# A change to a kernel

A Trainium2 kernel in Tile for eight cores. Each change is traced through the code before it is run; then its result is given, and at the end why.

## The inputs

From the reference program:

~~~python
kernel_name = 'mk_macaron_d1_jaxref_r8_c119d0'
~~~

The reference program's inputs, by name, type and shape, before any split over the cores:

~~~text
L0_attn_hidden_states: bfloat16 [4, 512, 256]
L0_attn_wq_a: bfloat16 [256, 64]
L0_attn_q_a_norm_w: bfloat16 [64]
L0_attn_wq_b: bfloat16 [64, 2048]
L0_attn_wkv_a: bfloat16 [256, 128]
L0_attn_kv_a_norm_w: bfloat16 [64]
L0_attn_wkv_b: bfloat16 [64, 2048]
L0_attn_wo: bfloat16 [1024, 256]
L0_ffn_gate_kernel: bfloat16 [256, 8]
L0_ffn_w0_kernel: bfloat16 [8, 256, 512]
L0_ffn_w1_kernel: bfloat16 [8, 256, 512]
L0_ffn_wo_kernel: bfloat16 [8, 512, 256]
~~~

## The kernel

This version passes the check below. Parts that the changes do not touch are left out, as marked.

~~~python
import contextlib
import functools
import math
import ml_dtypes
import numpy as np
import concourse.bass as bass
from concourse import mybir
from concourse.libnrt import (
    PhysicalAddress,
    get_dma_mask_from_physical,
    logical_to_physical_core_id,
)
P = 128
BF = mybir.dt.bfloat16
F32 = mybir.dt.float32
I32 = mybir.dt.int32
ACT = mybir.ActivationFunctionType
ALU = mybir.AluOpType
NE, EMB, MLP, NH, T = 8, 256, 512, 16, 256
NP = NH // 2
SCALE = 128 ** -0.5
KVW = 512 + 130
CAP = 64
ALL = [list(range(8))]
def input_shard_spec():
    return {"L0_attn_hidden_states": (("core_a", "core_b"), "hbm", None)}
def _rope_tables():
    dim, seq, base, factor, orig = 64, 512, 10000.0, 40.0, 512
    def mscale(scale, m):
        return 1.0 if scale <= 1 else 0.1 * m * math.log(scale) + 1.0
    ex = np.arange(0, dim, 2, dtype=np.float64) / dim
    extra = 1.0 / base**ex
    inter = 1.0 / (factor * base**ex)
    def corr(n):
        return dim * math.log(orig / (n * 2 * math.pi)) / (2 * math.log(base))
    low = max(math.floor(corr(32.0)), 0)
    high = min(math.ceil(corr(1.0)), dim - 1)
    if low == high:
        high = high + 0.001
    ramp = np.clip((np.arange(dim // 2, dtype=np.float64) - low) / (high - low), 0.0, 1.0)
    mask = 1.0 - ramp
    inv = inter * (1.0 - mask) + extra * mask
    fr = np.outer(np.arange(seq, dtype=np.float64), inv)
    emb = np.concatenate([fr, fr], axis=-1)
    msc = mscale(factor, 0.707) / mscale(factor, 0.0)
    return (np.cos(emb) * msc).astype(np.float32), (np.sin(emb) * msc).astype(np.float32)
@functools.cache
def _phys(logical, node):
    return logical_to_physical_core_id(logical, node, trn_type="TRN2")
def kernel(tc, ins, outs):
    nc = tc.nc
    V, S, G, PE, SP = nc.vector, nc.scalar, nc.gpsimd, nc.tensor, nc.sync
    ET = mybir.EngineType
# ... lines 54 to 79 left out
    ):
        peer = ap_.tile([P, KVW], BF, name="peer")
        gat = ap_.tile([P, 8, 2, EMB], BF, name="gat")
        dwarm = wp.tile([P, 512], BF, name="dwarm")
# ... lines 84 to 89 left out
        x_sb = ap_.tile([P, 2, EMB], BF, name="x_sb")
        cst = wp.tile([P, 320], BF, name="cst")
        idb, tri, iota = cst[:, 0:128], cst[:, 128:256], cst[:, 256:320]
        SP.dma_start(out=x_sb[:, 0, :], in_=x_in[0, 0:P])
        wg16 = wp.tile([P, 2, NE], BF, name="wg16")
        S.dma_start(out=x_sb[:, 1, :], in_=x_in[0, P:T])
        S.dma_start(out=cst[:], in_=cst_d[:, :])
        wgf = wp.tile([P, 2, 2, NE], F32, name="wgf")
        ones = wp.tile([P, P], BF, name="ones")
        idf = wp.tile([P, P], F32, name="idf")
        G.memset(ones[:], 1.0)
        w0 = [wp.tile([P, 2, MLP], BF, name=f"w0_{e}") for e in range(NE)]
        w1 = [wp.tile([P, 2, MLP], BF, name=f"w1_{e}") for e in range(NE)]
        wo = [wp.tile([P, 4, EMB], BF, name=f"wo_{e}") for e in range(NE)]
        def load_expert(e):
            SP.dma_start(out=w0[e][:], in_=ins["L0_ffn_w0_kernel"][e].rearrange("(k p) m -> p k m", p=P))
            SP.dma_start(out=w1[e][:], in_=ins["L0_ffn_w1_kernel"][e].rearrange("(k p) m -> p k m", p=P))
            SP.dma_start(out=wo[e][:], in_=ins["L0_ffn_wo_kernel"][e].rearrange("(k p) m -> p k m", p=P))
        wqn = wp.tile([64, NH, 64], BF, name="wqn")
        wqp = wp.tile([64, NH, 64], BF, name="wqp")
        wkn = wp.tile([64, NH, 64], BF, name="wkn")
        wvn = wp.tile([64, NH, 64], BF, name="wvn")
        wao = wp.tile([P, NP, EMB], BF, name="wao")
        wa = wp.tile([P, 2, 256], BF, name="wa")
        nw = wp.tile([P, 2], BF, name="nw")
        ktab = wp.tile([P, 2, 2, 64], F32, name="ktab")
        qtab = wp.tile([P, 2, T], F32, name="qtab")
# ... lines 117 to 131 left out
        SP.dma_start(out=nw[0:64, 1:2], in_=ins["L0_attn_kv_a_norm_w"][:].unsqueeze(1))
        SP.dma_start(out=nw[64:128, 1:2], in_=ins["L0_attn_kv_a_norm_w"][:].unsqueeze(1))
        SP.dma_start(out=ktab[:], in_=ktab_d[bass.ds(half, 1)].rearrange("o p t c d -> (o p) t c d"))
        SP.dma_start(out=qtab[:], in_=qtab_d[bass.ds(half, 1)].rearrange("o p c d -> (o p) c d"))
        SP.dma_start(out=wao[:], in_=ins["L0_attn_wo"].rearrange("(q r) n -> r q n", r=P))
        mhalf = wp.tile([P, 2], F32, name="mhalf")
        eps5 = wp.tile([P, 1], F32, name="eps5")
        dum = wp.tile([P, 8], F32, name="dum")
        kc = wp.tile([P, 2], BF, name="kc")
        G.memset(kc[:, 0:1], 4.0)
        G.memset(kc[:, 1:2], 128.0)
        G.memset(mhalf[:], -0.5)
        V.memset(dum[:], 0.0)
        def table(func, dep):
            S.activation(out=dum[0:1, 0:1], in_=dep, func=func)
        def rsqrt_pool(dst, var, eps):
            ve = wk.tile(list(var.shape), F32, name="ve")
            V.tensor_scalar(out=ve[:], in0=var, scalar1=eps, scalar2=None, op0=ALU.add)
            G.tensor_tensor(out=dst, in0=ve[:], in1=mhalf[:, 0:var.shape[1]], op=ALU.pow)
        def rsqrt_act(dst, var, eps):
            ln = wk.tile(list(var.shape), F32, name="lnv")
            S.activation(out=ln[:], in_=var, func=ACT.Ln, bias=eps[:])
            S.activation(out=dst, in_=ln[:], func=ACT.Exp, scale=-0.5)
        def warm(n, cols=512):
            t = ps.tile([P, 512], F32, name="h")
            for _ in range(n):
                PE.matmul(out=t[:, 0:cols], lhsT=dwarm[:, 0:128], rhs=dwarm[:, 0:cols], start=True, stop=True)
        def ln_stats(src):
            st = wk.tile([P, 6], F32, name="bnst")
            mv = wk.tile([P, 2], F32, name="mv")
            V.bn_stats(out=st[:], in_=src)
            V.bn_aggr(out=mv[:], in_=st[:])
            return mv
        fsl = ap_.tile([P, 2, T], BF, name="fsl")
        fit = ap_.tile([P, 4, T], BF, name="fit")
        fs = ap_.tile([P, 32], F32, name="fs")
        class Ffn:
            def __init__(self, src, tag, final):
                self.src, self.tag, self.final = src, tag, final
                self.acc = [src[:, t, :] for t in range(2)]
                def pair(shape, dt, name):
                    return [ap_.tile(shape, dt, name=f"{name}{tag}{t}") for t in range(2)]
                self.xTT = ap_.tile([P, 2, 2, P], BF, name="xT" + tag)
# ... lines 175 to 183 left out
                self.itp = [ap_.tile([P, 4, P], BF, name=f"itp{e}") if final is not None and tag == "b" else None for e in range(NE)]
                self.yp[0] = [wk.tile([P, EMB], BF, name=f"yp{t}") for t in range(2)]
                for t in range(2):
                    G.memset(self.yp[0][t][64 * t:64 * t + 64], 0.0)
            def stats(self, t):
                mv = ln_stats(self.src[:, t, :])
                rstd = wk.tile([P, 2], F32, name="rstd")
                rsqrt_pool(rstd[:, 0:1], mv[:, 1:2], 1e-5)
                self.mv[t] = mv, rstd
            def rhalf(self, t):
                rstd = self.mv[t][1]
                G.tensor_scalar(out=rstd[:, 1:2], in0=rstd[:, 0:1], scalar1=-0.5, scalar2=None, op0=ALU.mult)
            def norm(self, t):
                mv, rstd = self.mv[t]
                V.tensor_scalar(out=self.xh[t][:], in0=self.src[:, t, :], scalar1=mv[:, 0:1], scalar2=rstd[:, 0:1],
                                op0=ALU.subtract, op1=ALU.mult)
            def flip(self, t, cp=None, big=False):
                pT = ps.tile([P, 2, P], BF, name="h") if big else pm.tile([P, 2, P], BF, name="m")
                for k in range(2):
                    PE.transpose(out=pT[:, k, :], in_=self.xh[t][:, k * P:(k + 1) * P], identity=idb)
                (cp or V.tensor_copy)(out=self.xT[t], in_=pT[:])
            def gate_t(self, t, cp):
                pT = pm.tile([P, 2, P], self.src.dtype, name="m")
                for k in range(2):
                    PE.transpose(out=pT[:, k, :], in_=self.src[:, t, k * P:(k + 1) * P], identity=idb if self.src.dtype == BF else idf[:])
                cp(out=self.gT[t][:], in_=pT[:])
            def gate_mm(self, t):
                lgp = self.gt[t] = pm.tile([P, NE], F32, name="m")
                for k in range(2):
                    PE.matmul(out=lgp[:], lhsT=self.gT[t][:, k, :], rhs=wgf[:, t, k, :], start=(k == 0), stop=(k == 1))
            def gate_a(self, t):
                m8 = wk.tile([P, 8], F32, name="m8")
                V.max(out=m8[:], in_=self.gt[t][:])
                self.gt[t] = self.gt[t], m8
            def gate_b(self, t, th=True):
                lg, m8 = self.gt[t]
                V.tensor_scalar(out=self.mkb[t][:], in0=lg[:], scalar1=m8[:, 1:2], scalar2=0.25, op0=ALU.is_ge, op1=ALU.mult)
                self.lgm = getattr(self, "lgm", {})
                lgs = wk.tile([P, NE], F32, name="lgs")
                V.tensor_copy(out=lgs[:], in_=lg[:])
                self.lgm[t] = lgs, m8
                if th:
                    self.gate_th(t)
            def gate_th(self, t):
                lg, m8 = self.lgm[t]
                rstd = self.mv[t][1]
                nb = wk.tile([P, 1], F32, name="nb")
                V.tensor_scalar(out=nb[:], in0=m8[:, 0:1], scalar1=m8[:, 1:2], scalar2=rstd[:, 1:2], op0=ALU.add, op1=ALU.mult)
                self.th[t] = wk.tile([P, NE], F32, name="th")
                S.activation(out=self.th[t][:], in_=lg[:], func=ACT.Tanh, bias=nb[:], scale=rstd[:, 0:1])
            def gate_p(self, t):
                pos = pm.tile([P, NE], F32, name="m")
                PE.matmul(out=pos[:], lhsT=tri, rhs=self.mkb[t][:], start=True, stop=True)
                self.gt[t] = pos
            def gate_c(self, t):
                pos = self.gt[t]
                pm_ = wk.tile([P, NE], BF, name="posm")
                V.scalar_tensor_tensor(out=pm_[:], in0=self.mkb[t][:], scalar=-128.0, in1=pos[:], op0=ALU.mult, op1=ALU.add)
                self.gt[t] = pm_
            def gate_w(self, t):
                V.scalar_tensor_tensor(out=self.cw[t][:], in0=self.th[t][:], scalar=1.0, in1=self.mkb[t][:], op0=ALU.add, op1=ALU.mult)
            def gate_d(self, t):
                V.tensor_tensor(out=self.oh[t][:], in0=iota.unsqueeze(1).to_broadcast([P, NE, CAP]),
                                in1=self.gt[t][:].unsqueeze(2).to_broadcast([P, NE, CAP]), op=ALU.is_equal)
            def gate_e(self, t):
                G.tensor_tensor(out=self.ohw[t][:], in0=self.oh[t][:],
                                in1=self.cw[t][:].unsqueeze(2).to_broadcast([P, NE, CAP]), op=ALU.mult)
            def flip_oh(self, t):
                pT = pm.tile([P, 4, P], BF, name="m")
                for p in range(4):
                    PE.transpose(out=pT[:, p, :], in_=self.ohw[t][:, 2 * p:2 * p + 2, :].rearrange("p a b -> p (a b)"), identity=idb)
                V.tensor_copy(out=self.ohwT[t][:], in_=pT[:])
            def _hid(self, key, e, rhs, mid=None):
                for w, wt in enumerate((w0[e], w1[e])):
                    hp = ps.tile([P, 4, P], F32, name="h")
# ... lines 259 to 262 left out
                    if w == 0:
                        sl = self.sl = wk.tile([P, 4, P], BF, name="sl")
# ... lines 265 to 267 left out
                self.h1[key] = hp, sl
            def hid(self, e, t, mid=None):
                self._hid((e, t), e, lambda k: self.xT[t][:, k, :], mid)
            def mul(self, *key):
                hp, sl = self.h1.pop(key)
                it = self.its[key] = wk.tile([P, 4, P], BF, name="it")
                V.tensor_tensor(out=it[:], in0=hp[:], in1=sl[:], op=ALU.mult)
            def proj(self, *key):
                it = self.its.pop(key)
                if key not in self.ys:
                    self.ys[key] = pm.tile([P, EMB], F32, name="m")
                y = self.ys[key]
                for m in range(4):
                    PE.matmul(out=y[:], lhsT=it[:, m, :], rhs=wo[key[0]][:, m, :], start=(m == 0), stop=(m == 3))
            def add(self, e, t):
                y = self.ys.pop((e, t))
                dst = wk.tile([P, EMB], F32, name="accs")
                col = e ^ t
                V.scalar_tensor_tensor(out=dst[:], in0=y[:], scalar=self.cw[t][:, col:col + 1], in1=self.acc[t],
                                       op0=ALU.mult, op1=ALU.add)
                self.acc[t] = dst[:]
            def gather(self, p):
                xg = pm.tile([P, 2, 2, P], F32, name="m")
                first = 1 if p == 0 else 0
                for t in range(2):
                    for k in range(2):
                        for i in range(first, 2):
                            off = (i ^ t) * CAP
                            PE.matmul(out=xg[:, i, k, off:off + CAP], lhsT=self.xh[t][:, k * P:(k + 1) * P],
                                      rhs=self.oh[t][:, 2 * p + (i ^ t), :], start=True, stop=True)
                x = self.xg[p] = wk.tile([P, 2, 2, P], BF, name="xgs")
                S.copy(out=x[:, first:2], in_=xg[:, first:2])
            def shid(self, e):
                p, i = e // 2, e % 2
                self._hid((e,), e, lambda k: self.xg[p][:, i, k, :])
            def gatherh(self, p, t):
                xg = pm.tile([P, 2, 2, CAP], F32, name="m")
                first = 1 if p == 0 else 0
                for k in range(2):
                    for i in range(first, 2):
                        PE.matmul(out=xg[:, i, k, :], lhsT=self.xh[t][:, k * P:(k + 1) * P],
                                  rhs=self.oh[t][:, 2 * p + (i ^ t), :], start=True, stop=True)
                x = self.xg[p, t] = wk.tile([P, 2, 2, CAP], BF, name="xgh")
                S.copy(out=x[:, first:2], in_=xg[:, first:2])
            def flowh(self, e, t):
                p, i = e // 2, e % 2
                hp = ps.tile([P, 2, 4, CAP], F32, name="h")
                for w, wt in enumerate((w0[e], w1[e])):
                    for m in range(4):
                        for k in range(2):
                            PE.matmul(out=hp[:, w, m, :], lhsT=wt[:, k, m * P:(m + 1) * P], rhs=self.xg[p, t][:, i, k, :],
                                      start=(k == 0), stop=(k == 1))
                sl = wk.tile([P, 4, CAP], BF, name="slh")
                S.activation(out=sl[:], in_=hp[:, 0], func=ACT.Silu)
                self.h1[e, t, "h"] = hp, sl
            def mulh(self, e, t):
                hp, sl = self.h1.pop((e, t, "h"))
                if (e,) not in self.its:
                    self.its[e,] = self.itp[e]
                off = (e % 2 ^ t) * CAP
                V.tensor_tensor(out=self.its[e,][:, :, off:off + CAP], in0=hp[:, 1], in1=sl[:], op=ALU.mult)
            def yout(self, e):
                p, i = e // 2, e % 2
                y = self.ys.pop((e,))
                if i == 0:
                    self.yp[p] = [wk.tile([P, EMB], BF, name=f"yp{t}") for t in range(2)]
                yp = self.yp[p]
                cp = S.copy if e == 7 or self.tag == "b" else V.tensor_copy
                cp(out=yp[1 - i][64:128], in_=y[64:128])
                cp(out=yp[i][0:64], in_=y[0:64])
            def scatter(self, p):
                if p == 0:
                    self.sx = pm.tile([P, 2, EMB], F32, name="m")
                for t in range(2):
                    PE.matmul(out=self.sx[:, t, :], lhsT=self.ohwT[t][:, p, :], rhs=self.yp[p][t][:],
                              start=(p == 0 and t == 0), stop=(p == 3), skip_group_check=True)
            def finish(self, t):
                V.tensor_tensor(out=self.final[:, t, :], in0=self.sx[:, t, :], in1=self.acc[t], op=ALU.add)
            def flag(self, bad=None):
                fl = pm.tile([1, 48], F32, name="m")
                n = 14
                for lo, t, c0, c1 in ((0, 0, 1, 8), (7, 1, 2, 8), (13, 1, 0, 1)):
                    PE.matmul(out=fl[:, lo:lo + c1 - c0], lhsT=kc[:, 0:1], rhs=self.mkb[t][:, c0:c1], start=True, stop=True)
                if bad is not None:
                    n = 46
                    PE.matmul(out=fl[:, 14:46], lhsT=kc[:, 1:2], rhs=bad, start=True, stop=True)
                fi = ap_.tile([1, 1], I32, name="flag" + self.tag)
                V.tensor_reduce(out=fi[:], in_=fl[:, 0:n], axis=mybir.AxisListType.X, op=ALU.max)
                return fi
            def dense(self, experts, clear, hp=None):
                hp = hp or [[ps.tile([P, 2, T], F32, name="h") for _ in range(2)] for _ in range(2)]
                for e in experts:
                    for w, wt in enumerate((w0[e], w1[e])):
                        for m in range(4):
                            for k in range(2):
                                PE.matmul(out=hp[m // 2][w][:, m % 2, :].rearrange("p (t c) -> p t c", t=2),
                                          lhsT=wt[:, k, m * P:(m + 1) * P], rhs=self.xTT[:, :, k, :], start=(k == 0), stop=(k == 1))
                    for j in range(2):
                        S.activation(out=fsl[:], in_=hp[j][0][:], func=ACT.Silu)
                        V.tensor_tensor(out=fit[:, 2 * j:2 * j + 2, :], in0=hp[j][1][:], in1=fsl[:], op=ALU.mult)
                    for t in range(2):
                        y = hp[t][0][:, 0, :]
                        for m in range(4):
                            PE.matmul(out=y, lhsT=fit[:, m, t * P:(t + 1) * P], rhs=wo[e][:, m, :], start=(m == 0), stop=(m == 3))
                        col = e ^ t
                        V.scalar_tensor_tensor(out=self.acc[t], in0=y, scalar=self.cw[t][:, col:col + 1], in1=self.acc[t],
                                               op0=ALU.mult, op1=ALU.add)
                if clear:
                    V.memset(self.sx[:], 0.0)
                    for t in range(2):
                        V.memset(self.ohwT[t][:], 0.0)
# ... lines 379 to 399 left out
            def sum_sx(self, t):
                dst = wk.tile([P, EMB], F32, name="accs")
                V.tensor_tensor(out=dst[:], in0=self.sx[:, t, :], in1=self.acc[t], op=ALU.add)
                self.acc[t] = dst[:]
            def add_fin(self, e, t):
                col = e ^ t
                V.scalar_tensor_tensor(out=self.final[:, t, :], in0=self.ys.pop((e, t))[:], scalar=self.cw[t][:, col:col + 1],
                                       in1=self.acc[t], op0=ALU.mult, op1=ALU.add)
            def sparse(self, hooks):
                def flow(e):
                    self.shid(e)
                    self.mul(e)
                def down(e):
                    self.proj(e)
                    self.yout(e)
                def hook(k):
                    for fn in hooks.get(k, ()):
                        fn()
                self.gather(1)
                flow(1)
                hook(1)
                flow(2)
                hook(2)
                down(1)
                flow(3)
                hook(3)
                self.gather(2)
                self.scatter(0)
                down(2)
                flow(4)
                hook(4)
                down(3)
                flow(5)
                hook(5)
                self.gather(3)
                self.scatter(1)
                down(4)
                flow(6)
                hook(6)
                down(5)
                flow(7)
                self.scatter(2)
                hook(7)
                down(6)
                down(7)
                hook(8)
                self.scatter(3)
        qsc = wp.tile([64, 1], F32, name="qsc")
        ksc = wp.tile([P, 2], F32, name="ksc")
        vsc = wp.tile([P, 1], F32, name="vsc")
        WB = wp.tile([64, NH, 32, 2], BF, name="WB")
        WkBD = wp.tile([P, NP, 128], BF, name="WkBD")
        WvBD = wp.tile([P, NP, 128], BF, name="WvBD")
        WqT = wp.tile([P, NP, 64], BF, name="WqT")
        WS = wp.tile([64, NP, 128], BF, name="WS")
        Wvo = wp.tile([P, NP, EMB], BF, name="Wvo")
        def prep_pool():
            G.memset(eps5[:], 1e-5)
            G.memset(WkBD[:], 0.0)
            G.memset(WvBD[:], 0.0)
            G.memset(ksc[:], 1.0)
        def prep_sc():
            G.tensor_scalar(out=qsc[:], in0=nw[0:64, 0:1], scalar1=8.0 * SCALE, scalar2=None, op0=ALU.mult)
            G.tensor_scalar(out=vsc[:], in0=nw[:, 1:2], scalar1=8.0, scalar2=None, op0=ALU.mult)
            G.tensor_scalar(out=ksc[64:128, 0:1], in0=nw[64:128, 1:2], scalar1=8.0, scalar2=None, op0=ALU.mult)
            G.tensor_scalar(out=ksc[0:64, 1:2], in0=nw[0:64, 1:2], scalar1=8.0, scalar2=None, op0=ALU.mult)
        def prep_wa():
            raw = wa[:, :, 128:192].rearrange("p k (j o) -> p k j o", o=2)
            rot = wa[:, :, 192:256].rearrange("p k (j o) -> p k j o", o=2)
            G.tensor_scalar(out=rot[:, :, :, 0], in0=raw[:, :, :, 1], scalar1=-1.0, scalar2=None, op0=ALU.mult)
            G.tensor_copy(out=rot[:, :, :, 1], in_=raw[:, :, :, 0])
        def prep_wb():
            qpe = wqp[:].rearrange("r h (j o) -> r h j o", o=2)
            G.tensor_scalar(out=WB[:, :, :, 0], in0=qpe[:, :, :, 1], scalar1=-1.0, scalar2=None, op0=ALU.mult)
            G.tensor_copy(out=WB[:, :, :, 1], in_=qpe[:, :, :, 0])
        def prep_flip(src):
            tq = ps.tile([P, NP, 64], BF, name="h")
            for q in range(NP):
                PE.transpose(out=tq[:, q, :], in_=src[:, 2 * q:2 * q + 2, :].rearrange("r h d -> r (h d)"), identity=idb[0:64, 0:64])
            return tq
        def prep_bd(tq, dst, swap, cps):
            cps[0](out=dst[0:64, :, swap:swap + 64], in_=tq[0:64])
            cps[1](out=dst[64:128, :, 64 - swap:128 - swap], in_=tq[64:128])
        def prep_ws(g):
            mp = ps.tile([64, 4, 128], F32, name="h")
            for q in range(4):
                PE.matmul(out=mp[:, q, :], lhsT=WqT[:, g * 4 + q, :], rhs=WkBD[:, g * 4 + q, :], start=True, stop=True)
            S.copy(out=WS[:, g * 4:g * 4 + 4, :], in_=mp[:])
        def prep_wvo(g, act):
            vp = ps.tile([P, 2, EMB], F32, name="h")
            for q in range(2):
                PE.matmul(out=vp[:, q, :], lhsT=WvBD[:, g * 2 + q, :], rhs=wao[:, g * 2 + q, :], start=True, stop=True)
            if act:
                S.activation(out=Wvo[:, g * 2:g * 2 + 2, :], in_=vp[:], func=ACT.Copy, scale=vsc[:])
            else:
                V.tensor_scalar(out=Wvo[:, g * 2:g * 2 + 2, :], in0=vp[:], scalar1=vsc[:], scalar2=None, op0=ALU.mult)
        table(ACT.Silu, dum[0:1, 1:2])
        x1 = ap_.tile([P, 2, EMB], F32, name="x1")
        f1 = Ffn(x_sb, "a", x1)
# ... lines 499 to 505 left out
        wsum = pm.tile([P, NE], F32, name="m")
# ... lines 507 to 509 left out
        V.scalar_tensor_tensor(out=wgf[:, 0], in0=wsum[:].unsqueeze(1).to_broadcast([P, 2, NE]), scalar=-1.0 / EMB, in1=wg16[:],
                               op0=ALU.mult, op1=ALU.add)
# ... lines 512 to 521 left out
        f1.hid(0, 0, mid=lambda: (f1.gate_b(0), f1.gate_p(0)))
# ... lines 523 to 535 left out
        G.tensor_copy(out=idf[:], in_=idb)
# ... lines 537 to 540 left out
        x2T = ap_.tile([P, 2, 2, P], BF, name="x2T")
        mine = ap_.tile([P, KVW], BF, name="mine")
        cm = mine[:, 512:642].rearrange("p (t c) -> p t c", t=2)
        keyT = mine[:, 0:512].rearrange("p (h k) -> p h k", h=2)
        qcp = ap_.tile([P, 2, 64], BF, name="qcp")
        kcat = ap_.tile([P, 2, 192], BF, name="kcat")
        kAB = ap_.tile([P, 2, 2, 64], F32, name="kAB")
        qlT = ap_.tile([64, 2, P], BF, name="qlT")
        ssq = ap_.tile([P, 2, 2], F32, name="ssq")
        rst = ap_.tile([P, 2, 2], F32, name="rst")
        junk = ap_.tile([P, 2, 2, 64], F32, name="junk")
        xc = ap_.tile([P, 2, EMB], BF, name="xc")
        lats, latp, mv2, rs2, st2, epq, lnv = {}, {}, {}, {}, {}, {}, {}
        G.memset(cm[:, :, 64:65], 1.0)
        def lat_aggr(t):
            mv2[t] = mv = wk.tile([P, 2], F32, name="mv")
            V.bn_aggr(out=mv[:], in_=st2[t][:])
            rs2[t] = wk.tile([P, 1], F32, name="rs2")
            rsqrt_pool(rs2[t][:], mv[:, 1:2], 1e-5)
            epq[t] = wk.tile([P, 1], F32, name="epq")
            G.tensor_scalar(out=epq[t][:], in0=mv[:, 1:2], scalar1=1e-5, scalar2=64e-6, op0=ALU.add, op1=ALU.mult)
        def lat_center(t):
            V.tensor_scalar(out=xc[:, t, :], in0=x1[:, t, :], scalar1=mv2[t][:, 0:1], scalar2=None, op0=ALU.subtract)
        def lat_stats(t):
            st2[t] = wk.tile([P, 6], F32, name="bnst")
            V.bn_stats(out=st2[t][:], in_=x1[:, t, :])
        def lat_flip(t):
            pT = pm.tile([P, 2, P], BF, name="m")
            for k in range(2):
                PE.transpose(out=pT[:, k, :], in_=xc[:, t, k * P:(k + 1) * P], identity=idb)
            V.tensor_copy(out=x2T[:, t], in_=pT[:])
        def lat_mm(t):
            lq = lats[t] = pm.tile([P, P], F32, name="m")
            lp = latp[t] = ps.tile([P, 2, 64], F32, name="h")
            for k in range(2):
                PE.matmul(out=lq[:], lhsT=x2T[:, t, k, :], rhs=wa[:, k, 0:128], start=(k == 0), stop=(k == 1))
            for k in range(2):
                PE.matmul(out=lp[:].rearrange("p c d -> p (c d)"), lhsT=x2T[:, t, k, :], rhs=wa[:, k, 128:256], start=(k == 0), stop=(k == 1))
        def lat_sq(t):
            for i in range(2):
                S.activation(out=junk[:, t, i], in_=lats[t][:, i * 64:i * 64 + 64], func=ACT.Square, accum_out=ssq[:, t, i:i + 1])
        def lat_ln(t):
            lnv[t] = wk.tile([P, 2], F32, name="lnv")
            S.activation(out=lnv[t][:], in_=ssq[:, t, :], func=ACT.Ln, bias=epq[t][:])
        def lat_exp(t):
            S.activation(out=rst[:, t, :], in_=lnv[t][:], func=ACT.Exp, scale=-0.5)
        def lat_pe(t):
            V.scalar_tensor_tensor(out=kAB[:, t], in0=latp[t][:], scalar=rs2[t][:], in1=ktab[:, t], op0=ALU.mult, op1=ALU.mult)
        def lat_pa(t):
            V.tensor_tensor(out=kcat[:, t, :].rearrange("p (a d) -> p a d", d=64)[:, 0:3:2, :],
                            in0=kAB[:, t, 0:1, :].to_broadcast([P, 2, 64]), in1=kAB[:, t, 1:2, :].to_broadcast([P, 2, 64]), op=ALU.add)
        def lat_scale_q(t):
            S.activation(out=qcp[:, t, :], in_=lats[t][:, 0:64], func=ACT.Copy, scale=rst[:, t, 0:1])
        def lat_scale_k(t):
            V.tensor_scalar(out=kcat[:, t, 64:128], in0=lats[t][:, 64:128], scalar1=rst[:, t, 1:2], scalar2=None, op0=ALU.mult)
        def lat_cm(t):
            S.copy(out=cm[:, t, 0:64], in_=kcat[:, t, 64:128])
        def lat_k(t, act):
            kT = pm.tile([P, 2, P], BF, name="m")
            PE.transpose(out=kT[:, 0, :], in_=kcat[:, t, 0:128], identity=idb)
            PE.transpose(out=kT[:, 1, :], in_=kcat[:, t, 64:192], identity=idb)
            for h in range(2):
                dst = keyT[:, h, t * P:(t + 1) * P]
                if act:
                    S.activation(out=dst, in_=kT[:, h, :], func=ACT.Copy, scale=ksc[:, h:h + 1])
                else:
                    V.tensor_scalar(out=dst, in0=kT[:, h, :], scalar1=ksc[:, h:h + 1], scalar2=None, op0=ALU.mult)
        def lat_q(t):
            qT = pm.tile([64, P], BF, name="m")
            PE.transpose(out=qT[:], in_=qcp[:, t, :], identity=idb)
            S.activation(out=qlT[:, t, :], in_=qT[:], func=ACT.Copy, scale=qsc[:])
        def guard1():
            rv1 = nc.values_load(fl1[0:1, 0:1], engines=[ET.PE, ET.Activation, ET.DVE])
            for lo, hi in ((1, 5), (5, 8)):
                with tc.If(rv1 > CAP, preferred_fallthrough_block=False):
                    f1.dense(range(lo, hi), hi == 8)
        fl = {}
        def flips(**kw):
            for k, w in kw.items():
                fl[k] = prep_flip(w)
        hooks1 = {
            1: [lambda: f1.proj(0, 0), lambda: f1.flip_oh(0), lambda: f1.proj(0, 1)],
            2: [lambda: f1.add(0, 0), lambda: f1.flip_oh(1)],
            3: [lambda: f1.add(0, 1)],
            8: [lambda: flips(q=wqn, k=wkn)],
        }
        prep_wa()
        prep_wb()
        f1.sparse(hooks1)
        S.copy(out=WqT[:], in_=fl["q"][:])
        prep_bd(fl["k"], WkBD, 64, (S.copy, S.copy))
        guard1()
        f1.finish(0)
        f1.finish(1)
        flips(v=wvn)
        lat_stats(0)
        lat_stats(1)
        qt = ap_.tile([P, 2, 2, NP, P], BF, name="qt")
        ex = {}
        ctxT = [ap_.tile([P, NP, P], BF, name=f"ctxT{t}") for t in range(2)]
        rcs = ap_.tile([P, 8, 4], F32, name="rcs")
        rcl = ap_.tile([P, 32], F32, name="rcl")
        bad = ap_.tile([P, 32], BF, name="bad")
        x2 = ap_.tile([P, 2, EMB], F32, name="x2")
        ctxn = {}
        def qprep(u, add_eng, cp_act=False):
            t, g = u // 4, u % 4
            rb = pm.tile([P, 2, 2, P], F32, name="m")
            sp_ = pm.tile([P, 2, P], F32, name="m")
            for p in range(2):
                q = 2 * g + p
                PE.matmul(out=rb[:, p, 0, :], lhsT=wqp[:, 2 * q:2 * q + 2, :].rearrange("r h d -> r (h d)"), rhs=qlT[:, t, :], start=True, stop=True)
                PE.matmul(out=rb[:, p, 1, :], lhsT=WB[:, 2 * q:2 * q + 2].rearrange("r h j o -> r (h j o)"), rhs=qlT[:, t, :], start=True, stop=True)
            for p in range(2):
                PE.matmul(out=sp_[:, p, :], lhsT=WS[:, 2 * g + p, :], rhs=qlT[:, t, :], start=True, stop=True)
            tt = wk.tile([P, 2, 2, P], BF, name="tt")
            V.tensor_tensor(out=tt[:], in0=rb[:], in1=qtab[:, :, t * P:(t + 1) * P].unsqueeze(1).to_broadcast([P, 2, 2, P]), op=ALU.mult)
            gs = slice(2 * g, 2 * g + 2)
            cp = S.copy if cp_act else V.tensor_copy
            cp(out=qt[0:64, t, 1, gs, :], in_=sp_[0:64])
            cp(out=qt[64:128, t, 0, gs, :], in_=sp_[64:128])
            add_eng.tensor_tensor(out=qt[64:128, t, 1, gs, :], in0=tt[64:128, :, 0, :], in1=tt[64:128, :, 1, :], op=ALU.add)
            add_eng.tensor_tensor(out=qt[0:64, t, 0, gs, :], in0=tt[0:64, :, 0, :], in1=tt[0:64, :, 1, :], op=ALU.add)
        def score(u, s, kv):
            t, g = u // 4, u % 4
            x = ex[u, s] = wk.tile([P, 2, 2, 2, P], BF, name=f"ex{s}")
            for kt in range(2):
                sc = ps.tile([P, 2, 2, P], F32, name="h")
                for h in range(2):
                    PE.matmul(out=sc[:, h], lhsT=kv[:, h * T + kt * P:h * T + (kt + 1) * P],
                              rhs=qt[:, t, h, 2 * g:2 * g + 2, :], start=True, stop=True)
                S.activation(out=x[:, kt], in_=sc[:], func=ACT.Exp)
        def ctx(u):
            cx = pm.tile([P, 2, 2, 65], F32, name="m")
# ... lines 675 to 683 left out
            cn = ctxn[u] = wk.tile([P, 2, 2, 64], BF, name="ctxn")
            V.tensor_tensor(out=cn[:], in0=cx[:, :, :, 0:64], in1=rc.to_broadcast([P, 2, 2, 64]), op=ALU.mult)
        def flipc(u, cp=V.tensor_copy, big=False):
            t, g = u // 4, u % 4
            cT = ps.tile([P, 2, P], BF, name="h") if big else pm.tile([P, 2, P], BF, name="m")
            for p in range(2):
                PE.transpose(out=cT[:, p, :], in_=ctxn[u][:, p].rearrange("p h d -> p (h d)"), identity=idb)
            cp(out=ctxT[t][:, 2 * g:2 * g + 2, :], in_=cT[:])
        aos = {}
        def wvo(t, g0, g1):
            if g0 == 0:
                aos[t] = ps.tile([P, EMB], F32, name="h") if t else pm.tile([P, EMB], F32, name="m")
            for q in range(2 * g0, 2 * g1):
                PE.matmul(out=aos[t][:], lhsT=ctxT[t][:, q, :], rhs=Wvo[:, q, :], start=(q == 0), stop=(q == NP - 1))
            if g1 == 4:
                V.tensor_tensor(out=x2[:, t, :], in0=aos[t][:], in1=x1[:, t, :], op=ALU.add)
        def exact_attention(sc, tp):
            fx = fsl[:].rearrange("p a (b c) -> p (a b) c", c=P)
            fxT = fit[:, 0:2, :].rearrange("p a (b c) -> p (a b) c", c=P)
            fc = ap_.tile([P, 2, 64], BF, name="fc")
            fm = ap_.tile([P, 2], F32, name="fm")
            for t in range(2):
                for q in range(NP):
# ... lines 707 to 723 left out
                    V.tensor_copy(out=ctxT[t][:, q, :], in_=tp[:, 0, :])
                for q in range(NP):
                    PE.matmul(out=sc[:, 1, :], lhsT=ctxT[t][:, q, :], rhs=Wvo[:, q, :], start=(q == 0), stop=(q == NP - 1))
                V.tensor_tensor(out=x2[:, t, :], in0=sc[:, 1, :], in1=x1[:, t, :], op=ALU.add)
        S.preload_act_table_set("natural_log_exp_and_others")
        prep_ws(0)
        lat_aggr(0)
        lat_aggr(1)
        lat_center(0)
        lat_center(1)
        lat_flip(0)
        lat_flip(1)
        prep_bd(fl["v"], WvBD, 0, (V.tensor_copy, V.tensor_copy))
        lat_mm(0)
        lat_mm(1)
        prep_sc()
        lat_sq(0)
        lat_pe(0)
        lat_ln(0)
        lat_pa(0)
        lat_exp(0)
        lat_scale_q(0)
        lat_pe(1)
        lat_scale_k(0)
        lat_sq(1)
        lat_pa(1)
        prep_wvo(0, False)
        lat_q(0)
        prep_ws(1)
        lat_ln(1)
        lat_exp(1)
        lat_scale_k(1)
        lat_k(0, False)
        qprep(0, V, True)
        lat_scale_q(1)
        lat_k(1, True)
# ... lines 760 to 768 left out
        cc.wait_inc(rv_kv, 16, acquire=[peer[:]])
        qprep(1, V)
        score(0, 0, mine)
        lat_q(1)
        prep_wvo(1, True)
        qprep(2, G)
        score(1, 0, mine)
        prep_wvo(2, True)
        score(0, 1, peer)
        qprep(3, V)
        prep_wvo(3, True)
        fin = gat[:, 0]
        f2 = Ffn(x2, "b", fin)
# ... lines 782 to 815 left out
        f2.hid(0, 0, mid=lambda: (wvo(1, 2, 4), f2.gatherh(0, 0), f2.gatherh(1, 0)))
# ... lines 817 to 838 left out
        f2.mulh(3, 0)
        f2.flowh(4, 0)
        f2.gatherh(0, 1)
        f2.gatherh(1, 1)
        f2.flowh(5, 0)
        f2.mulh(4, 0)
        f2.flip_oh(0)
        f2.gate_th(1)
        f2.flowh(1, 1)
        f2.mulh(5, 0)
        f2.gate_w(1)
        f2.gate_e(1)
        f2.mulh(1, 1)
        f2.flowh(6, 0)
        f2.proj(1)
        f2.yout(1)
        f2.mulh(6, 0)
        f2.flowh(2, 1)
        f2.flip(1)
        f2.flowh(7, 0)
        f2.mulh(2, 1)
        f2.add(0, 0)
        f2.gatherh(2, 1)
        f2.flowh(3, 1)
        f2.mulh(7, 0)
        f2.proj(2)
        f2.mulh(3, 1)
        f2.yout(2)
        rflat = rcs[:].rearrange("p a b -> p (a b)")
        G.tensor_scalar(out=rcl[:], in0=rflat, scalar1=1e-20, scalar2=1e20, op0=ALU.max, op1=ALU.min)
        V.tensor_tensor(out=bad[:], in0=rcl[:], in1=rflat, op=ALU.not_equal)
        f2.flip_oh(1)
        f2.flowh(4, 1)
        f2.proj(3)
        f2.mulh(4, 1)
        f2.yout(3)
# ... lines 875 to 892 left out
        f2.hid(0, 1, mid=lambda: f2.proj(7))
# ... lines 894 to 902 left out
        with ok.Else():
            f2.acc = accs
            hp = [[ps.tile([P, 2, T], F32, name="h"), ps.tile([P, 2, T], F32, name="h")],
                  [ps.tile([P, 2, T], F32, name="h"), pm.tile([P, 2, T], F32, name="m")]]
            sc = hp[0][0]
            tp = pm.tile([P, 4, P], BF, name="m")
# ... lines 909 to 935 left out
        S.dma_start(out=ov[:, :, 1], in_=gat[:, :, 1, :])
~~~

## The check

Each version is built for the chip and then run in the instruction-level simulator with its race detector on. The run must end, and the outputs must be finite and agree with the reference within bounds. A version can fail by a data race, a semaphore race, a deadlock, NaN or inf, wrong values, a read of memory that it has not written, or a refusal by the build. The simulator fills memory that was never written with NaN and refuses most reads of bytes that still belong to an earlier tile. Tile gives a tile its slot at its first write; tiles of one tag take their slots in the order in which the code first writes them, while other ready work may be reordered; a deadlock over slots is found when the kernel is built. The race detector takes semaphore waits and drains, with what follows from them, as order. Queue order serves between TensorE's matmuls and transposes, except in the row-tile case below; on another engine it does not order a compute instruction's write after an earlier compute instruction's read, whatever the distance. It also counts as data races, when nothing orders them, two engines on one PSUM bank and 32-partition quadrant, reads included; two matmuls from different row tiles of one tiling mode into one bank and quadrant; and two Pool instructions in which different Q7 cores both read or both write the same 16 partitions, the cores being counted from each operand's start partition. A wait on an engine's compute instruction covers its earlier compute instructions. Most reads of SBUF or PSUM bytes last written under another tensor's name are refused, padding included.

## Change 1, to the kernel above

~~~diff
--- before.py
+++ after.py
@@ -22,6 +22,7 @@
 KVW = 512 + 130
 CAP = 64
 ALL = [list(range(8))]
+EXPSET = "natural_log_exp_and_others"
 def input_shard_spec():
     return {"L0_attn_hidden_states": (("core_a", "core_b"), "hbm", None)}
 def _rope_tables():
@@ -110,7 +111,8 @@
         wkn = wp.tile([64, NH, 64], BF, name="wkn")
         wvn = wp.tile([64, NH, 64], BF, name="wvn")
         wao = wp.tile([P, NP, EMB], BF, name="wao")
-        wa = wp.tile([P, 2, 256], BF, name="wa")
+        wa = wp.tile([P, 2, 192], BF, name="wa")
+        wac = wp.tile([P, 2, 256], BF, name="wac")
         nw = wp.tile([P, 2], BF, name="nw")
         ktab = wp.tile([P, 2, 2, 64], F32, name="ktab")
         qtab = wp.tile([P, 2, T], F32, name="qtab")
@@ -136,6 +138,7 @@
         SP.dma_start(out=wao[:], in_=ins["L0_attn_wo"].rearrange("(q r) n -> r q n", r=P))
         mhalf = wp.tile([P, 2], F32, name="mhalf")
         eps5 = wp.tile([P, 1], F32, name="eps5")
+        nmu = wp.tile([P, 2], F32, name="nmu")
         dum = wp.tile([P, 8], F32, name="dum")
         kc = wp.tile([P, 2], BF, name="kc")
         G.memset(kc[:, 0:1], 4.0)
@@ -326,15 +329,16 @@
                     self.its[e,] = self.itp[e]
                 off = (e % 2 ^ t) * CAP
                 V.tensor_tensor(out=self.its[e,][:, :, off:off + CAP], in0=hp[:, 1], in1=sl[:], op=ALU.mult)
-            def yout(self, e):
+            def yout(self, e, cps=None):
                 p, i = e // 2, e % 2
                 y = self.ys.pop((e,))
                 if i == 0:
                     self.yp[p] = [wk.tile([P, EMB], BF, name=f"yp{t}") for t in range(2)]
                 yp = self.yp[p]
-                cp = S.copy if e == 7 or self.tag == "b" else V.tensor_copy
-                cp(out=yp[1 - i][64:128], in_=y[64:128])
-                cp(out=yp[i][0:64], in_=y[0:64])
+                cp = S.copy if self.tag == "b" else V.tensor_copy
+                c0, c1 = cps or (cp, cp)
+                c0(out=yp[1 - i][64:128], in_=y[64:128])
+                c1(out=yp[i][0:64], in_=y[0:64])
             def scatter(self, p):
                 if p == 0:
                     self.sx = pm.tile([P, 2, EMB], F32, name="m")
@@ -440,10 +444,6 @@
                 flow(7)
                 self.scatter(2)
                 hook(7)
-                down(6)
-                down(7)
-                hook(8)
-                self.scatter(3)
         qsc = wp.tile([64, 1], F32, name="qsc")
         ksc = wp.tile([P, 2], F32, name="ksc")
         vsc = wp.tile([P, 1], F32, name="vsc")
@@ -455,6 +455,8 @@
         Wvo = wp.tile([P, NP, EMB], BF, name="Wvo")
         def prep_pool():
             G.memset(eps5[:], 1e-5)
+            for t in range(2):
+                G.tensor_scalar(out=nmu[:, t:t + 1], in0=f1.mv[t][0][:, 0:1], scalar1=-1.0, scalar2=None, op0=ALU.mult)
             G.memset(WkBD[:], 0.0)
             G.memset(WvBD[:], 0.0)
             G.memset(ksc[:], 1.0)
@@ -463,28 +465,40 @@
             G.tensor_scalar(out=vsc[:], in0=nw[:, 1:2], scalar1=8.0, scalar2=None, op0=ALU.mult)
             G.tensor_scalar(out=ksc[64:128, 0:1], in0=nw[64:128, 1:2], scalar1=8.0, scalar2=None, op0=ALU.mult)
             G.tensor_scalar(out=ksc[0:64, 1:2], in0=nw[0:64, 1:2], scalar1=8.0, scalar2=None, op0=ALU.mult)
-        def prep_wa():
-            raw = wa[:, :, 128:192].rearrange("p k (j o) -> p k j o", o=2)
-            rot = wa[:, :, 192:256].rearrange("p k (j o) -> p k j o", o=2)
+        def sum_wa():
+            ws = pm.tile([P, 192], F32, name="m")
+            for k in range(2):
+                PE.matmul(out=ws[:], lhsT=ones[:], rhs=wa[:, k, :], start=(k == 0), stop=(k == 1))
+            return ws
+        def prep_wa(ws):
+            V.scalar_tensor_tensor(out=wac[:, :, 0:192], in0=ws[:].unsqueeze(1).to_broadcast([P, 2, 192]), scalar=-1.0 / EMB,
+                                   in1=wa[:], op0=ALU.mult, op1=ALU.add)
+            raw = wac[:, :, 128:192].rearrange("p k (j o) -> p k j o", o=2)
+            rot = wac[:, :, 192:256].rearrange("p k (j o) -> p k j o", o=2)
             G.tensor_scalar(out=rot[:, :, :, 0], in0=raw[:, :, :, 1], scalar1=-1.0, scalar2=None, op0=ALU.mult)
             G.tensor_copy(out=rot[:, :, :, 1], in_=raw[:, :, :, 0])
-        def prep_wb():
+        def prep_wb(h0, h1):
             qpe = wqp[:].rearrange("r h (j o) -> r h j o", o=2)
-            G.tensor_scalar(out=WB[:, :, :, 0], in0=qpe[:, :, :, 1], scalar1=-1.0, scalar2=None, op0=ALU.mult)
-            G.tensor_copy(out=WB[:, :, :, 1], in_=qpe[:, :, :, 0])
+            hs = slice(h0, h1)
+            G.tensor_scalar(out=WB[:, hs, :, 0], in0=qpe[:, hs, :, 1], scalar1=-1.0, scalar2=None, op0=ALU.mult)
+            G.tensor_copy(out=WB[:, hs, :, 1], in_=qpe[:, hs, :, 0])
         def prep_flip(src):
-            tq = ps.tile([P, NP, 64], BF, name="h")
+            tq = pm.tile([P, NP, 64], BF, name="m") if src is wqn else ps.tile([P, NP, 64], BF, name="h")
             for q in range(NP):
                 PE.transpose(out=tq[:, q, :], in_=src[:, 2 * q:2 * q + 2, :].rearrange("r h d -> r (h d)"), identity=idb[0:64, 0:64])
             return tq
         def prep_bd(tq, dst, swap, cps):
             cps[0](out=dst[0:64, :, swap:swap + 64], in_=tq[0:64])
             cps[1](out=dst[64:128, :, 64 - swap:128 - swap], in_=tq[64:128])
-        def prep_ws(g):
-            mp = ps.tile([64, 4, 128], F32, name="h")
+        wsp = {}
+        def prep_ws(g, evac=True):
+            mp = wsp[g] = ps.tile([64, 4, 128], F32, name="h")
             for q in range(4):
                 PE.matmul(out=mp[:, q, :], lhsT=WqT[:, g * 4 + q, :], rhs=WkBD[:, g * 4 + q, :], start=True, stop=True)
-            S.copy(out=WS[:, g * 4:g * 4 + 4, :], in_=mp[:])
+            if evac:
+                WSc(g)
+        def WSc(g):
+            S.copy(out=WS[:, g * 4:g * 4 + 4, :], in_=wsp[g][:])
         def prep_wvo(g, act):
             vp = ps.tile([P, 2, EMB], F32, name="h")
             for q in range(2):
@@ -550,51 +564,54 @@
         rst = ap_.tile([P, 2, 2], F32, name="rst")
         junk = ap_.tile([P, 2, 2, 64], F32, name="junk")
         xc = ap_.tile([P, 2, EMB], BF, name="xc")
-        lats, latp, mv2, rs2, st2, epq, lnv = {}, {}, {}, {}, {}, {}, {}
+        lats, latp, st2, lnv = {}, {}, {}, {}
         G.memset(cm[:, :, 64:65], 1.0)
+        ve2 = ap_.tile([P, 2], F32, name="ve2")
+        rs2 = ap_.tile([P, 2], F32, name="rs2")
+        epq = ap_.tile([P, 2], F32, name="epq")
         def lat_aggr(t):
-            mv2[t] = mv = wk.tile([P, 2], F32, name="mv")
+            mv = wk.tile([P, 2], F32, name="mv")
             V.bn_aggr(out=mv[:], in_=st2[t][:])
-            rs2[t] = wk.tile([P, 1], F32, name="rs2")
-            rsqrt_pool(rs2[t][:], mv[:, 1:2], 1e-5)
-            epq[t] = wk.tile([P, 1], F32, name="epq")
-            G.tensor_scalar(out=epq[t][:], in0=mv[:, 1:2], scalar1=1e-5, scalar2=64e-6, op0=ALU.add, op1=ALU.mult)
+            V.tensor_scalar(out=ve2[:, t:t + 1], in0=mv[:, 1:2], scalar1=1e-5, scalar2=None, op0=ALU.add)
+        def lat_rs():
+            G.tensor_tensor(out=rs2[:], in0=ve2[:], in1=mhalf[:], op=ALU.pow)
+            V.tensor_scalar(out=epq[:], in0=ve2[:], scalar1=64e-6, scalar2=None, op0=ALU.mult)
         def lat_center(t):
-            V.tensor_scalar(out=xc[:, t, :], in0=x1[:, t, :], scalar1=mv2[t][:, 0:1], scalar2=None, op0=ALU.subtract)
+            S.activation(out=xc[:, t, :], in_=x1[:, t, :], func=ACT.Identity, bias=nmu[:, t:t + 1])
         def lat_stats(t):
             st2[t] = wk.tile([P, 6], F32, name="bnst")
             V.bn_stats(out=st2[t][:], in_=x1[:, t, :])
-        def lat_flip(t):
+        def lat_flip(t, cp):
             pT = pm.tile([P, 2, P], BF, name="m")
             for k in range(2):
                 PE.transpose(out=pT[:, k, :], in_=xc[:, t, k * P:(k + 1) * P], identity=idb)
-            V.tensor_copy(out=x2T[:, t], in_=pT[:])
+            cp(out=x2T[:, t], in_=pT[:])
         def lat_mm(t):
             lq = lats[t] = pm.tile([P, P], F32, name="m")
             lp = latp[t] = ps.tile([P, 2, 64], F32, name="h")
             for k in range(2):
-                PE.matmul(out=lq[:], lhsT=x2T[:, t, k, :], rhs=wa[:, k, 0:128], start=(k == 0), stop=(k == 1))
+                PE.matmul(out=lq[:], lhsT=x2T[:, t, k, :], rhs=wac[:, k, 0:128], start=(k == 0), stop=(k == 1))
             for k in range(2):
-                PE.matmul(out=lp[:].rearrange("p c d -> p (c d)"), lhsT=x2T[:, t, k, :], rhs=wa[:, k, 128:256], start=(k == 0), stop=(k == 1))
+                PE.matmul(out=lp[:].rearrange("p c d -> p (c d)"), lhsT=x2T[:, t, k, :], rhs=wac[:, k, 128:256], start=(k == 0), stop=(k == 1))
         def lat_sq(t):
             for i in range(2):
                 S.activation(out=junk[:, t, i], in_=lats[t][:, i * 64:i * 64 + 64], func=ACT.Square, accum_out=ssq[:, t, i:i + 1])
         def lat_ln(t):
             lnv[t] = wk.tile([P, 2], F32, name="lnv")
-            S.activation(out=lnv[t][:], in_=ssq[:, t, :], func=ACT.Ln, bias=epq[t][:])
+            S.activation(out=lnv[t][:], in_=ssq[:, t, :], func=ACT.Ln, bias=epq[:, t:t + 1])
         def lat_exp(t):
             S.activation(out=rst[:, t, :], in_=lnv[t][:], func=ACT.Exp, scale=-0.5)
         def lat_pe(t):
-            V.scalar_tensor_tensor(out=kAB[:, t], in0=latp[t][:], scalar=rs2[t][:], in1=ktab[:, t], op0=ALU.mult, op1=ALU.mult)
+            V.scalar_tensor_tensor(out=kAB[:, t], in0=latp[t][:], scalar=rs2[:, t:t + 1], in1=ktab[:, t], op0=ALU.mult, op1=ALU.mult)
         def lat_pa(t):
             V.tensor_tensor(out=kcat[:, t, :].rearrange("p (a d) -> p a d", d=64)[:, 0:3:2, :],
                             in0=kAB[:, t, 0:1, :].to_broadcast([P, 2, 64]), in1=kAB[:, t, 1:2, :].to_broadcast([P, 2, 64]), op=ALU.add)
         def lat_scale_q(t):
-            S.activation(out=qcp[:, t, :], in_=lats[t][:, 0:64], func=ACT.Copy, scale=rst[:, t, 0:1])
+            V.tensor_scalar(out=qcp[:, t, :], in0=lats[t][:, 0:64], scalar1=rst[:, t, 0:1], scalar2=None, op0=ALU.mult)
         def lat_scale_k(t):
             V.tensor_scalar(out=kcat[:, t, 64:128], in0=lats[t][:, 64:128], scalar1=rst[:, t, 1:2], scalar2=None, op0=ALU.mult)
         def lat_cm(t):
-            S.copy(out=cm[:, t, 0:64], in_=kcat[:, t, 64:128])
+            G.tensor_copy(out=cm[:, t, 0:64], in_=kcat[:, t, 64:128])
         def lat_k(t, act):
             kT = pm.tile([P, 2, P], BF, name="m")
             PE.transpose(out=kT[:, 0, :], in_=kcat[:, t, 0:128], identity=idb)
@@ -614,6 +631,7 @@
             for lo, hi in ((1, 5), (5, 8)):
                 with tc.If(rv1 > CAP, preferred_fallthrough_block=False):
                     f1.dense(range(lo, hi), hi == 8)
+                    S.preload_act_table_set(EXPSET)
         fl = {}
         def flips(**kw):
             for k, w in kw.items():
@@ -622,17 +640,25 @@
             1: [lambda: f1.proj(0, 0), lambda: f1.flip_oh(0), lambda: f1.proj(0, 1)],
             2: [lambda: f1.add(0, 0), lambda: f1.flip_oh(1)],
             3: [lambda: f1.add(0, 1)],
-            8: [lambda: flips(q=wqn, k=wkn)],
         }
-        prep_wa()
-        prep_wb()
         f1.sparse(hooks1)
+        S.preload_act_table_set(EXPSET)
+        f1.proj(6)
+        wsm = sum_wa()
+        f1.proj(7)
+        f1.yout(6, (S.copy, S.copy))
+        prep_wa(wsm)
+        f1.yout(7, (V.tensor_copy, S.copy))
+        flips(q=wqn)
+        f1.scatter(3)
+        guard1()
         S.copy(out=WqT[:], in_=fl["q"][:])
-        prep_bd(fl["k"], WkBD, 64, (S.copy, S.copy))
-        guard1()
         f1.finish(0)
         f1.finish(1)
-        flips(v=wvn)
+        lat_center(0)
+        lat_center(1)
+        prep_wb(0, 4)
+        flips(k=wkn)
         lat_stats(0)
         lat_stats(1)
         qt = ap_.tile([P, 2, 2, NP, P], BF, name="qt")
@@ -725,38 +751,41 @@
                 for q in range(NP):
                     PE.matmul(out=sc[:, 1, :], lhsT=ctxT[t][:, q, :], rhs=Wvo[:, q, :], start=(q == 0), stop=(q == NP - 1))
                 V.tensor_tensor(out=x2[:, t, :], in0=sc[:, 1, :], in1=x1[:, t, :], op=ALU.add)
-        S.preload_act_table_set("natural_log_exp_and_others")
-        prep_ws(0)
+        lat_flip(0, S.copy)
         lat_aggr(0)
         lat_aggr(1)
-        lat_center(0)
-        lat_center(1)
-        lat_flip(0)
-        lat_flip(1)
-        prep_bd(fl["v"], WvBD, 0, (V.tensor_copy, V.tensor_copy))
+        lat_rs()
+        lat_flip(1, V.tensor_copy)
+        warm(1)
+        prep_bd(fl["k"], WkBD, 64, (S.copy, V.tensor_copy))
         lat_mm(0)
         lat_mm(1)
+        prep_ws(0, False)
         prep_sc()
+        prep_wb(4, 16)
         lat_sq(0)
+        lat_sq(1)
         lat_pe(0)
+        lat_pa(0)
         lat_ln(0)
-        lat_pa(0)
+        lat_ln(1)
         lat_exp(0)
+        lat_exp(1)
+        lat_pe(1)
+        lat_pa(1)
+        WSc(0)
+        flips(v=wvn)
+        warm(1)
         lat_scale_q(0)
-        lat_pe(1)
         lat_scale_k(0)
-        lat_sq(1)
-        lat_pa(1)
-        prep_wvo(0, False)
+        lat_scale_q(1)
+        lat_scale_k(1)
         lat_q(0)
+        lat_k(0, False)
+        lat_k(1, True)
+        qprep(0, V, True)
         prep_ws(1)
-        lat_ln(1)
-        lat_exp(1)
-        lat_scale_k(1)
-        lat_k(0, False)
-        qprep(0, V, True)
-        lat_scale_q(1)
-        lat_k(1, True)
+        prep_bd(fl["v"], WvBD, 0, (V.tensor_copy, V.tensor_copy))
         lat_cm(0)
         lat_cm(1)
         for arm in tc.SwitchCoreId([ET.Pool], n=512):
@@ -770,6 +799,7 @@
         qprep(1, V)
         score(0, 0, mine)
         lat_q(1)
+        prep_wvo(0, False)
         prep_wvo(1, True)
         qprep(2, G)
         score(1, 0, mine)
@@ -842,28 +872,28 @@
         f2.gatherh(1, 1)
         f2.flowh(5, 0)
         f2.mulh(4, 0)
-        f2.flip_oh(0)
-        f2.gate_th(1)
         f2.flowh(1, 1)
         f2.mulh(5, 0)
-        f2.gate_w(1)
-        f2.gate_e(1)
+        f2.flip_oh(0)
+        f2.flowh(6, 0)
         f2.mulh(1, 1)
-        f2.flowh(6, 0)
+        f2.gate_th(1)
+        f2.gatherh(2, 1)
+        f2.flowh(2, 1)
         f2.proj(1)
         f2.yout(1)
         f2.mulh(6, 0)
-        f2.flowh(2, 1)
-        f2.flip(1)
+        f2.gate_w(1)
+        f2.gate_e(1)
         f2.flowh(7, 0)
         f2.mulh(2, 1)
-        f2.add(0, 0)
-        f2.gatherh(2, 1)
+        f2.flip(1)
         f2.flowh(3, 1)
         f2.mulh(7, 0)
         f2.proj(2)
         f2.mulh(3, 1)
         f2.yout(2)
+        f2.add(0, 0)
         rflat = rcs[:].rearrange("p a b -> p (a b)")
         G.tensor_scalar(out=rcl[:], in0=rflat, scalar1=1e-20, scalar2=1e20, op0=ALU.max, op1=ALU.min)
         V.tensor_tensor(out=bad[:], in0=rcl[:], in1=rflat, op=ALU.not_equal)
~~~

### Trace

1. The diff, hunk by hunk.
- `EXPSET`: a string constant for the table set.
- `wa` shrinks to 192 columns; `wac` [P,2,256] BF is new.
- `nmu` [P,2] F32 is new.
- `yout` takes `cps`; the e==7 special case goes.
- `sparse` loses `down(6)`, `down(7)`, `hook(8)`, `scatter(3)`.
- `prep_pool` writes `nmu` from `f1.mv[t][0]`.
- `sum_wa` (tag m), `prep_wa(ws)`, `prep_wb(h0,h1)`; `prep_flip(wqn)` moves to tag m; `prep_ws` splits off `WSc`.
- `ve2`, `rs2`, `epq` become [P,2] tiles; `lat_center` moves to ScalarE, `lat_scale_q` to VectorE, `lat_cm` to Pool; `lat_mm` reads `wac`.
- `guard1` reloads the table in its branch and now runs before the `WqT` copy.
- The tail of FFN 1, the latent sequence and part of the f2 sequence are reordered; `prep_wvo(0, False)` moves later.

2. `wa` and `wac`. Who writes each byte? `prep_wa` writes `wac[:, :, 0:192]` on VectorE and Pool fills 192:256 from 128:192. `lat_mm` reads `wac` 0:128 and 128:256, all written. The loads of `wa` are left out. Formerly the rotation at 192:256 was made on chip from 128:192, so the loads had only 0:192 to supply. SBUF grows by under 1 KiB per partition, so no space sum is needed.

3. Is the arithmetic right? `sum_wa` multiplies `ones` by both k halves, giving every partition the column sum over 256 rows. `scalar=-1.0 / EMB` then subtracts the column mean. With zero-mean columns, any constant taken from a row of `x1` drops out, so centering by the mean of the FFN 1 source (`nmu`) is as good as the mean of `x1`, apart from BF16 rounding. `bn_aggr` still gives the variance of `x1`: `ve2 = var + 1e-5`, `rs2 = ve2^-0.5`, `epq = ve2 * 64e-6`, the same product as the removed code. Both columns of `ve2` are written by `lat_aggr(0)` and `lat_aggr(1)` before `lat_rs`. Values hold.

4. Does `nmu` have its source? `stats` stores `self.mv[t] = mv, rstd`, so `[0][:, 0:1]` is the mean. The call of `prep_pool` is in left-out lines, so its place after both `stats` calls is not visible and is not guessed at. The `mv` tiles live longer, but the next `mv` tiles printed are the ones in `lat_aggr`; Pool's read precedes them in code, so the release comes.

5. Operand legality. `prep_wa` has one PSUM input and one SBUF input on VectorE. `lat_scale_q` reads PSUM on VectorE. `lat_cm` on Pool reads `kcat` and writes `cm`, both SBUF; the PSUM page of the Trainium skill forbids Pool only PSUM. `nmu`, `rs2` and `WB` are SBUF too. Identity with a [P,1] bias is an ordinary affine ACTIVATE.

6. FFN 1 tail, tag m. Live tiles in code order: `sx` from `scatter(0)`, then ys(6), `wsm`, ys(7): four, and `fl["q"]` would be a fifth. Can that jam? ys(6) is released by the two `S.copy` in `yout(6)`, which need only `proj(6)` and a `yp` pair. `wsm` is released by one VectorE instruction. Neither waits on a tile allocated later, so even with fewer slots the PE simply waits.

7. `yout(7, (V.tensor_copy, S.copy))`: VectorE reads partitions 64:128 and ScalarE 0:64 of one bank. Those are different quadrants, and Tile serializes same-bank pairs within a tensor as well. `prep_bd(fl["k"], ..., (S.copy, V.tensor_copy))` is the same case. `yp[3]` is fully written: e=6 writes yp1[64:128] and yp0[0:64]; e=7 writes yp0[64:128] and yp1[0:64]. `scatter(3)` follows both and has stop at p==3.

8. `guard1` before `finish`. `dense` takes four `ps` tiles. Which are live there? The FFN hidden tiles were freed by `mul`, and `prep_flip(wqn)` now sits in `pm`, so none printed. `sx` is cleared only after `scatter(3)`, and `finish` comes after. `fl["q"]` stays in `pm` across the branch, and `dense` never writes it. The branch ends with its own preload, so Silu inside does not leave the later Ln/Exp without their set; the ACTIVATE page says a load is put before any activation needing one anyway.

9. Latent sequence, tag h: `fl["k"]` ends at `prep_bd`; then `latp[0]`, `latp[1]`, `wsp[0]`, three live. `lat_pe(0)`, `lat_pe(1)` and `WSc(0)` release them; `fl["v"]`, `warm` and `prep_ws(1)` follow, at most three. Tag m: `lats[0]`, `lats[1]`, freed by the four scale calls before `lat_q(0)`; `qprep(0)` then needs two. No cycle. `lnv` has two live, as `bnst` always had in the same pool.

10. Are first reads covered? `qprep(0)` uses heads 0..3 of `WB` (`prep_wb(0, 4)`) and `WS` 0,1 (`WSc(0)`). `qprep(1)` uses `WS` 2,3, also in group 0. `qprep(2)` needs group 1, from `prep_ws(1)` earlier in code. `prep_ws(0)` needs `WqT` and both `WkBD` halves, both earlier. `prep_wvo(0, False)` follows the v `prep_bd` and `prep_sc`.

11. Pool cores. `prep_wb` starts at partition 0 in both parts, so core k meets the same 16 partitions each time. `lat_cm` is full height. The start-64 op in `prep_sc` next to the full-height `vsc` op is untouched; the new `prep_wb(4, 16)` beside it covers partitions 0:64 from start 0, adding no shift of cores. `lat_cm` needs `kcat` from VectorE, hence a wait on a later producer. The send of `mine` is left out; its earlier Pool writer, `G.memset(cm...)`, shows that a Pool write to `mine` was already among its dependences.

12. f2 reorder. `gatherh(2, 1)` now precedes `flowh(7, 0)`: live `xgh` are (3,0), (1,1), (2,1), three. Before, at `gatherh(1, 1)`, (2,0), (3,0), (0,1), (1,1) were all live, four, so nothing grows. ys(0,0) is held until after `yout(2)`: with it come one gather or flip tile and one ys, about three in tag m. Tag h holds two `flowh` tiles at once. `proj(1)` follows `mulh(1, 1)`, `proj(2)` follows `mulh(2, 1)`; `gate_w(1)` follows `gate_th(1)`; `flip_oh(1)` still follows `gate_e(1)`. `add(0, 0)` stays ahead of the later add steps.

13. Weighing. No printed line gives a certain fault. The riskiest new access is `nmu` read from `f1.mv`, with its call place unseen, closed only as far as `self.mv[t] = mv, rstd` shows; next is the longer tag-m chain at the FFN 1 tail, closed by `f1.yout(6, (S.copy, S.copy))`, which depends on nothing later. Rounding of `wac` to BF16 adds a small error. The forecast is a pass.

Verdict before the run: it passes the check (chance of passing: 76 in 100).

### Result

The version passed the check.

## Why change 1 passed

A near version deadlocked:

~~~text
concourse.bass_interp.DeadlockException: Deadlock detected!
Tile h_712 (needed by I-711, BassTileConditionalBlock from kernel.py::632) is waiting for a slot of tag 'h' (without tag= or offset=, a tile's tag is its name) of pool 'ps' (bufs=4); only 1 of that tag's slots is held (by h_695), but this control-flow block can't start until as many are free as its body uses.
If the tiles on a line above must be live at the same time, raise bufs= for their tag or give some of them another tag.
Core 0, ins I-837, BassTileConditionalBlock from kernel.py::632 deadlocked waiting for instruction I-828, InstMatmult from kernel.py::375 to complete in instruction I-837
[cut]
~~~

From that version to this one:

~~~diff
--- before.py
+++ after.py
@@ -484,5 +484,5 @@
             G.tensor_copy(out=WB[:, hs, :, 1], in_=qpe[:, hs, :, 0])
         def prep_flip(src):
-            tq = ps.tile([P, NP, 64], BF, name="h")
+            tq = pm.tile([P, NP, 64], BF, name="m") if src is wqn else ps.tile([P, NP, 64], BF, name="h")
             for q in range(NP):
                 PE.transpose(out=tq[:, q, :], in_=src[:, 2 * q:2 * q + 2, :].rearrange("r h d -> r (h d)"), identity=idb[0:64, 0:64])
~~~

The fragile place is `guard1()`, moved up to sit right after `flips(q=wqn)` and `f1.scatter(3)`, ahead of `S.copy(out=WqT[:], in_=fl["q"][:])`. Its `tc.If` calls `f1.dense`, whose body takes four `ps` tiles named `h`: `[[ps.tile([P, 2, T], F32, name="h") for _ in range(2)] for _ in range(2)]`.

The message states the deciding rule: pool `ps` has bufs=4, and the control-flow block cannot start until as many slots are free as its body uses. So no `h` tile may be live across the block.

In the near version `prep_flip` always used `ps`. The message shows exactly one held slot, h_695, blocking the conditional block. That tile is `fl["q"]`: the only line that differs moves this tile alone off tag `h`, and the deadlock is gone. Its reader, the `WqT` copy, is written after `guard1()`, and `tc.manual_schedule` holds ScalarE to the written order, so the slot cannot free before the block, and the block cannot start before the slot frees. The message does not name the tile's line.

The single differing line, `pm.tile([P, NP, 64], BF, name="m") if src is wqn`, puts that tile under tag `m`, and `dense` called without `hp` asks for no `m` tile. `flips(k=wkn)` and `flips(v=wvn)` remain in `ps` but come after the guard.

In the kernel before the change, the flips of `wqn` and `wkn` were both in `ps`, but the `WqT` copy and `prep_bd(fl["k"], ...)` stood before `guard1()`.

On a chip. No chip run of this version is shown, and a pass in the simulator leaves that open.

The trace in hindsight. The forecast was right. Step 8 decided it: it asked which `h` tiles are live at `guard1` and found `prep_flip(wqn)` moved to `pm`. It did not state that the block needs all four slots free at once, which makes even one live `h` tile fatal.

The count of `xgh` tiles in step 12 stands. At `gatherh(1, 1)` in the earlier order, (2,0) is still to be read by `flowh(5, 0)`, (3,0) by `flowh(6, 0)` and `flowh(7, 0)`, (0,1) by `flowh(1, 1)`, whose `e // 2` is 0, and (1,1) by `flowh(2, 1)` and `flowh(3, 1)`: four.

Steps 2, 4 and 11 rested partly on left-out lines; the pass settles `nmu`, the `wa` loads and the Pool order for the simulator.

To carry over. When a conditional block is moved ahead of the reader of a tile, count the slots its body takes in each tag and check that no tile of such a tag stays live across it beyond what bufs leaves free.
